# A change to a kernel

A Trainium2 kernel in raw Bass. Each change is traced through the code before it is run; then its result is given, and at the end why.

## The inputs

From the reference program:

~~~python
kernel_name = 'mk_sandwich_d4_jaxref_r8_2a1848'
~~~

The reference program's inputs, by name, type and shape:

~~~text
L0_attn_x: float32 [16, 256, 128]
L0_attn_v_first: float32 [8, 64, 128]
L0_attn_ln_pre_w: float32 [128]
L0_attn_ln_pre_b: float32 [128]
L0_attn_ln_attn_w: float32 [128]
L0_attn_ln_attn_b: float32 [128]
L0_attn_ln_ffn_w: float32 [128]
L0_attn_ln_ffn_b: float32 [128]
L0_attn_x_r: float32 [128]
L0_attn_x_w: float32 [128]
L0_attn_x_k: float32 [128]
L0_attn_x_v: float32 [128]
L0_attn_x_a: float32 [128]
L0_attn_x_g: float32 [128]
L0_attn_w0: float32 [128]
L0_attn_w1: float32 [128, 64]
L0_attn_w2: float32 [64, 128]
L0_attn_a0: float32 [128]
L0_attn_a1: float32 [128, 64]
L0_attn_a2: float32 [64, 128]
L0_attn_g1: float32 [128, 128]
L0_attn_g2: float32 [128, 128]
L0_attn_k_k: float32 [128]
L0_attn_k_a: float32 [128]
L0_attn_r_k: float32 [16, 8]
L0_attn_W_r: float32 [128, 128]
L0_attn_W_k: float32 [128, 128]
L0_attn_W_v: float32 [128, 128]
L0_attn_W_o: float32 [128, 128]
L0_attn_gn_w: float32 [128]
L0_attn_gn_b: float32 [128]
L0_attn_ffn_x_k: float32 [128]
L0_attn_W_ffn1: float32 [128, 512]
L0_attn_W_ffn2: float32 [512, 128]
L0_ffn_shared_w1: float32 [512, 128]
L0_ffn_shared_b1: float32 [512]
L0_ffn_shared_w2: float32 [128, 512]
L0_ffn_shared_b2: float32 [128]
L0_ffn_router_w: float32 [8, 128]
L0_ffn_router_b: float32 [8]
L0_ffn_spec_w1: float32 [8, 512, 128]
L0_ffn_spec_b1: float32 [8, 512]
L0_ffn_spec_w2: float32 [8, 128, 512]
L0_ffn_spec_b2: float32 [8, 128]
L1_attn_Wqkvg: float32 [512, 128]
L1_attn_bqkvg: float32 [512]
L1_attn_wave_frequency: float32 [16]
L1_attn_wave_damping: float32 [16]
L1_attn_wave_phase: float32 [16]
L1_attn_field_coupling: float32 [16, 16]
L1_attn_Wout: float32 [128, 128]
L1_attn_bout: float32 [128]
L1_ffn_wqkv: float32 [2, 128, 1536]
L1_ffn_q_scale: float32 [2, 64]
L1_ffn_k_scale: float32 [2, 64]
L1_ffn_wo: float32 [2, 512, 128]
L1_ffn_ln_g: float32 [2, 128]
L1_ffn_ln_b: float32 [2, 128]
L1_ffn_w1: float32 [2, 128, 682]
L1_ffn_b1: float32 [2, 682]
L1_ffn_w2: float32 [2, 341, 128]
L1_ffn_b2: float32 [2, 128]
L2_attn_W_in: float32 [128, 2320]
L2_attn_conv_w: float32 [256, 4]
L2_attn_conv_b: float32 [256]
L2_attn_delta_param: float32 [16]
L2_attn_W_gate: float32 [128, 256]
L2_attn_norm_w: float32 [256]
L2_attn_W_out: float32 [256, 128]
L2_ffn_gate_w: float32 [8, 128]
L2_ffn_w1: float32 [512, 8, 128]
L2_ffn_b1: float32 [8, 512]
L2_ffn_w2: float32 [128, 8, 512]
L2_ffn_b2: float32 [8, 128]
L3_attn_norm_scale: float32 [128]
L3_attn_w_in: float32 [128, 644]
L3_attn_conv_weight: float32 [4, 256]
L3_attn_conv_bias: float32 [256]
L3_attn_A_log: float32 [4]
L3_attn_dt_bias: float32 [4]
L3_attn_w_out: float32 [256, 128]
L3_ffn_ln1_weight: float32 [128]
L3_ffn_ln1_bias: float32 [128]
L3_ffn_ln2_weight: float32 [128]
L3_ffn_ln2_bias: float32 [128]
L3_ffn_qkv_weight: float32 [192, 128]
L3_ffn_proj_weight: float32 [128, 128]
L3_ffn_router_weight: float32 [128, 8]
L3_ffn_moe_w1: float32 [8, 128, 256]
L3_ffn_moe_w2: float32 [8, 256, 128]
~~~

## The kernel

This version passes the check below. Parts that the changes do not touch are left out, as marked.

~~~python
from contextlib import ExitStack
import numpy as np
import concourse.bass as bass
from concourse import mybir
F32 = mybir.dt.float32
BF16 = mybir.dt.bfloat16
ALU = mybir.AluOpType
ACT = mybir.ActivationFunctionType
AX = mybir.AxisListType
SEQS, SEQ, C = 16, 256, 128
P = 128
TILES = SEQS * SEQ // P
PAIRS = SEQS // 2
PT = 4
PN = PT * P
EPS = 1e-5
BIG = 1e30
class Core:
    def __init__(self, nc, ctx, dram):
        self.nc, self.ctx, self.dram = nc, ctx, dram
# ... lines 21 to 32 left out
        self.bank = [ctx.enter_context(nc.psum_tensor(f"bank{i}", [P, 512], F32)) for i in range(8)]
    def norm_buffers(self, name, rows, ctx=None):
        return [self.sb(f"{name}_parts", [P, rows, 6], ctx=ctx), self.sb(f"{name}_moments", [P, rows, 2], ctx=ctx),
                self.sb(f"{name}_rstd", [P, rows], ctx=ctx), self.sb(f"{name}_shifted", [P, rows], ctx=ctx)]
    def sb(self, name, shape, dtype=F32, ctx=None):
        return (ctx or self.ctx).enter_context(self.nc.sbuf_tensor(name, shape, dtype))
    def sem(self, name):
        handle = self.nc.alloc_semaphore(name)
        self.semaphores.append(handle)
        return handle
# ... lines 43 to 48 left out
        self.core, self.rows, self.eps = core, rows, eps
        self.parts, self.moments, self.rstd, self.shifted = buffers
# ... lines 51 to 73 left out
    def __init__(self, core, name, keep_rows, turned, last=False, bank=7):
        self.core, self.keep_rows, self.turned, self.last = core, keep_rows, turned, last
# ... lines 76 to 94 left out
        last = dve.tensor_tensor(x, x, core.branch[:], ALU.add)
# ... lines 96 to 132 left out
    nc, dram = core.nc, core.dram
# ... lines 134 to 228 left out
def moe_block(core, name, tail, shared, bias, normalised, chunks, capacity=None, source_t=None, base=None):
    nc, dram = core.nc, core.dram
    heads = EXPERTS + (1 if shared else 0)
# ... lines 232 to 234 left out
    with ExitStack() as ctx:
# ... lines 236 to 249 left out
        if capacity:
            earlier = core.sb(f"{name}_earlier", [P, P], ctx=ctx)
            ones = core.sb(f"{name}_ones", [P, P], ctx=ctx)
# ... lines 253 to 257 left out
        weights_in = core.sem(f"{name}_weights_in")
# ... lines 259 to 269 left out
        loads = 3 + (2 if bias else 0) + (1 if shared else 0) + (2 if capacity else 0)
# ... lines 271 to 282 left out
        def _(sp):
# ... lines 284 to 291 left out
            if capacity:
                sp.dma_start(earlier[:], dram["earlier"]).then_inc(weights_in, 16)
                sp.dma_start(ones[:], dram["ones"]).then_inc(weights_in, 16)
        @block.tensor
        def _(pe):
            pe.wait_ge(weights_in, 16 * loads)
# ... lines 298 to 361 left out
        def _(act):
            act.wait_ge(weights_in, 16 * loads)
            with act.Fori(0, PAIRS // 2) as m:
                for k in range(2):
                    act.wait_ge(logit_rows_up, m * 2 + k + 1)
                    act.wait_ge(logits_up, m * 2)
                    act.activation(logit_rows[:, k, :], rbank[k][0:EXPERTS, :], ACT.Identity,
                                   bias=router_b[:, 0:1] if shared else 0.0).then_inc(logit_rows_down, 1)
            act.wait_ge(exp_asked, 1)
            act.activation(weights[:], weights[:], ACT.Exp).then_inc(exp_done, 1)
            def pair(i, has_tail):
                for e in range(heads):
                    if (turn := slot_turn(i, e)) is not None:
                        act.wait_ge(out_up, turn)
                    for f in range(chunks):
                        n = e * chunks + f
                        act.wait_ge(hidden_up, i * per_pair + n + 1)
                        act.activation(hid[:, e % 2, f, :], hbank[n % 4][:], ACT.Gelu_apprx_tanh,
                                       bias=b1[:, n:n + 1] if bias else 0.0).then_inc(hidden_done, 1)
# ... lines 381 to 396 left out
        def _(dve):
# ... lines 398 to 405 left out
            if capacity:
                dve.sem_inc(picks_ready, 1)
                dve.wait_ge(weights_in, 16 * loads)
# ... lines 409 to 460 left out
class TurnedNorm:
    def __init__(self, core, name, ctx, bank, eps=None):
        self.core, self.bank = core, bank
        self.norm = Norm(core, name, PT, core.eps if eps is None else eps, core.norm_buffers(name, PT, ctx))
        self.rows = core.sb(f"{name}_rows", [P, PT, C], ctx=ctx)
        self.rows_ready, self.turned = core.sem(f"{name}_rows_ready"), core.sem(f"{name}_turned")
# ... lines 467 to 470 left out
    def dve_rows(self, dve, i, row_of):
        dve.wait_ge(self.turned, i)
# ... lines 473 to 475 left out
    def pe(self, pe, i):
# ... lines 477 to 480 left out
        last.then_inc(self.turned, 1)
    def act(self, act, i, out, scale, shift):
        act.wait_ge(self.turned, i + 1)
        return act.activation(out, self.bank[:], ACT.Identity, bias=shift, scale=scale).then_inc(self.taken, 1)
def attention_over_sequences(core):
    nc, dram = core.nc, core.dram
    HEADS, GROUPS, HD = 16, 4, 8
    PER = HEADS // GROUPS
    GW = (PER + 2) * HD
    LAGS = SEQS
    SCALE = float(1.0 / np.sqrt(HD).astype(np.float32))
    with ExitStack() as ctx:
        qkv = core.sb("attn_qkv", [P, TILES, GROUPS * GW], ctx=ctx)
        scores = core.sb("attn_scores", [P, TILES * HEADS, LAGS], ctx=ctx)
# ... lines 495 to 503 left out
        weights_in = core.sem("attn_weights_in")
# ... lines 505 to 558 left out
        with ExitStack() as inner:
# ... lines 560 to 598 left out
            def _(act):
                act.wait_ge(exp_asked, 1)
                act.activation(scores[:], scores[:], ACT.Exp).then_inc(exp_done, 1)
# ... lines 602 to 648 left out
        with ExitStack() as inner:
# ... lines 650 to 656 left out
            def _(dve):
                share_rows = share[:].rearrange("p (t h) -> p t h", h=HEADS)
                def scale(i):
# ... lines 660 to 721 left out
class Rms(Norm):
# ... lines 723 to 731 left out
    def scale(self, dve, turn, out_of, row_of):
# ... lines 733 to 736 left out
def ssm_block(core, name, tail, heads, mamba):
    nc, dram = core.nc, core.dram
    INNER, STATE, TAPS = 2 * C, 64, 4
# ... lines 740 to 742 left out
    bc_items = 2 if mamba else 2 * heads * STATE // P
    units = 2 * heads
    SPAN = 3 * P
    items = ([("turn_in", 0)] if mamba else []) + [("x", c) for c in range(CH)] + [("dt", 0)]
    bc_order = list(range(bc_items)) if mamba else [*range(bc_items // 2, bc_items), *range(bc_items // 2)]
    items += [("bc", b) for b in bc_order] + [("gate", g) for g in range(2)]
# ... lines 749 to 755 left out
    tail_at = (0, 2, 4, 6) if mamba else (1, 4, 7, 10)
    with ExitStack() as ctx:
        sb = lambda n, shape, dtype=F32: core.sb(f"{name}_{n}", shape, dtype, ctx=ctx)
        sem = lambda n: core.sem(f"{name}_{n}")
        wx, wdt = sb("wx", [P, INNER]), sb("wdt", [P, heads])
        wbc, wgate = sb("wbc", [P, bc_items, P if not mamba else STATE]), sb("wgate", [P, INNER])
# ... lines 762 to 768 stand in the diff
            x_rows = sb("x_rows", [P, PT, INNER])
# ... lines 770 to 776 stand in the diff
        gate = sb("gate", [P, PT, INNER])
        raw, bent, delta, logs, cum = (sb(n, [heads, PN]) for n in ("raw", "bent", "delta", "logs", "cum"))
        ones_dt = sb("ones_dt", [heads, SEQ])
        part16, parts = sb("part16", [heads, PN], BF16), sb("parts", [96, PN], BF16)
        decay, mixer = sb("decay", [P, 2, SPAN]), sb("mixer", [P, 2, SPAN])
# ... lines 782 to 785 left out
        if mamba:
            dt_rows, scores = sb("dt_rows", [P, PT, heads]), sb("scores", [P, SPAN])
# ... lines 788 to 796 left out
            rms = Rms(core, f"{name}_rms", PT, rms_eps, core.norm_buffers(f"{name}_rms", PT, ctx))
        weights_in, ready = sem("weights_in"), sem("ready")
        up = sem("work_up")
        down = [sem("work_down_even"), sem("work_down_odd")]
        padded_ready, conv_ready, x_bent = sem("padded_ready"), sem("conv_ready"), sem("x_bent")
# ... lines 802 to 813 stand in the diff
                w, i = late_items.index((kind, n)), i + 1
                if not (isinstance(i, int) and i == PAIRS):
                    w += LATE_AT
            elif isinstance(i, int) and i == 0:
                w = first_items.index((kind, n))
# ... lines 819 to 821 left out
            return i * W - len(late_items) + w, w % 2, i * (W // 2) - 1 + w // 2
        def wait_up(eng, i, kind, n):
            eng.wait_ge(up, place(i, kind, n)[0] + 1)
        @block.sync
        def _(sp):
# ... lines 827 to 834 stand in the diff
            pool.memset(ones_dt[:], 1.0)
            pool.memset(parts[:], 0.0)
            pool.memset(padded[:], 0.0)
            if not mamba:
# ... lines 839 to 860 left out
        def _(pe):
            pe.wait_ge(weights_in, 16 * loads)
            pe.wait_ge(folded, 1)
            source = in_rows[:]
            def run_item(i, kind, n):
                _, side, before = place(i, kind, n)
                if not (isinstance(before, int) and before < 1):
# ... lines 868 to 879 left out
                elif kind == "bc":
                    rows = STATE if mamba else P
# ... lines 882 to 919 left out
                last.then_inc(up, 1)
            def late_of(i):
                for kind, n in late_items:
                    run_item(i, kind, n)
# ... lines 924 to 961 stand in the diff
                    if h == 0 and not (isinstance(i, int) and j == 0):
                        pe.wait_ge(y_taken, i * 2 + j)
                    m = mixer[:, u % 2, :]
                    if not mamba:
                        c, k = divmod(h, EACH)
                        x = [x_wide[:, 2 * j + t, c, k * P:(k + 1) * P] for t in range(2)]
                        pe.matmul(ybank[:, c * SEQ:(c + 1) * SEQ], x[0], m[:, 0:SEQ], start=(k == 0), stop=False)
                        pe.matmul(ybank[:, c * SEQ + P:(c + 1) * SEQ], x[1], m[:, SEQ:SPAN], start=False,
                                  stop=(k == EACH - 1)).then_inc(y_up, 1)
                        return
                    at = [slice(t * INNER + h * HD, t * INNER + (h + 1) * HD) for t in range(2)]
# ... lines 973 to 975 left out
                    pe.matmul(ybank[:, at[1]], m[:, SEQ:SPAN], x[1], start=False, stop=True).then_inc(y_up, 1)
                if not mamba:
                    pe.wait_ge(staged, i + 1)
                for w, (kind, n) in enumerate(first_items[:-1]):
                    if w == LATE_AT and has_late:
                        late_of(i - 1)
                    item(kind, n)
                pe.wait_ge(parts_ready, i + 1)
# ... lines 984 to 993 stand in the diff
                    if u == tail_at[3] and has_late and tail.turned:
                        tail.pe(pe, i - 1)
            pair(0, False)
            with pe.Fori(1, PAIRS) as i:
                pair(i, True)
            late_of(PAIRS - 1)
            if tail.turned:
                tail.pe(pe, PAIRS - 1)
        @block.scalar
        def _(act):
            act.wait_ge(weights_in, 16 * loads)
# ... lines 1005 to 1007 left out
            if mamba:
                act.activation(head_cols[:, 1:2], head_cols[:, 1:2], ACT.Exp).then_inc(soft_ready, 1)
            def pair(i, has_late):
                def take(kind, n):
                    if has_late and (kind, n) == first_items[LATE_AT]:
# ... lines 1013 to 1016 left out
                if mamba:
                    bank, sign = take("turn_in", 0)
                    act.activation(in_t[:], bank[:], ACT.Identity, scale=cols[:, 0:1]).then_inc(sign, 1)
                for c in range(CH):
                    bank, sign = take("x", c)
                    act.wait_ge(conv_ready, i * CH)
                    ins = act.activation(padded[:, c, :, TAPS - 1:], bank[:].rearrange("p (j t) -> p j t", j=2),
                                         ACT.Identity)
                    ins.then_inc(sign, 1)
                act.drain()
                act.sem_inc(padded_ready, 1)
                bank, sign = take("dt", 0)
                act.wait_ge(parts_ready, i)
                act.activation(raw[:], bank[0:heads, :], ACT.Identity).then_inc(sign, 1)
                act.drain()
                act.activation(bent[:], raw[:], ACT.Abs, bias=head_cols[:, 0:1])
# ... lines 1033 to 1035 left out
                act.activation(bent[:], bent[:], ACT.Exp, scale=-1.0)
                act.drain()
                act.activation(bent[:], bent[:], ACT.Ln, bias=1.0)
                act.drain()
                act.sem_inc(raw_ready, 1)
                for b in bc_order:
                    if not mamba and b < bc_items // 2 and b % 2:
                        continue
                    bank, sign = take("bc", b)
                    rows = STATE if mamba else P
                    if b == bc_order[0]:
                        act.wait_ge(scores_up, i * (2 if mamba else units))
                    if mamba:
                        act.activation(bc[0:rows, b, :], bank[0:rows, :], ACT.Identity).then_inc(sign, 1)
# ... lines 1050 to 1060 stand in the diff
                    act.activation(gate[:].rearrange("p t c -> p (t c)")[:, g * PN:(g + 1) * PN], bank[:],
                                   ACT.Silu if mamba else ACT.Sigmoid).then_inc(sign, 1)
                for c in range(CH):
# ... lines 1064 to 1080 stand in the diff
            def late_of(i):
                turned_y(i, 1)
                if not mamba:
                    act.drain()
                    act.sem_inc(summed, 1)
# ... lines 1086 to 1102 left out
            pair(0, False)
            with act.Fori(1, PAIRS) as i:
                pair(i, True)
            late_of(PAIRS - 1)
            if tail.turned:
# ... lines 1108 to 1115 stand in the diff
                dve.wait_ge(soft_ready, 1)
                dve.tensor_scalar(head_cols[:, 1:2], head_cols[:, 1:2], -1.0, None, ALU.mult)
            else:
                for c in range(CH):
                    dve.tensor_scalar(wout[:, c, :], wout[:, c, :], cols[:, c:c + 1], None, ALU.mult)
            dve.drain()
            dve.sem_inc(folded, 1)
            def used(i):
                if not (isinstance(i, int) and i == 0):
                    wait_up(dve, i - 1, "turn_x", CH - 1)
            def take_gated(i, j):
                dve.wait_ge(y_up, i * units + (j + 1) * heads)
# ... lines 1128 to 1131 left out
                else:
                    at = slice(j * SEQ, (j + 1) * SEQ)
# ... lines 1134 to 1138 left out
            def take_out(i):
# ... lines 1140 to 1142 left out
                else:
                    rms.scale(dve, i, lambda r: core.branch[:, r, :], lambda r: core.branch[:, r, :])
                dve.drain()
            def pair(i, has_late):
                if mamba:
                    rms.find_moments(dve, lambda r: core.normed[:, i * PT + r, :])
                    used(i)
                    rms.scale(dve, i, lambda r: scaled[:, r, :],
# ... lines 1151 to 1154 left out
                if has_late:
                    take_gated(i - 1, 1)
                dve.wait_ge(padded_ready, i + 1)
                for k in range(TAPS):
                    for c in range(CH):
                        tap = taps[:, c, k:k + 1]
                        shifted = padded[:, c, :, k:k + SEQ]
                        if k == 0:
                            ins = dve.tensor_scalar(conv[:, c], shifted, tap, taps[:, c, TAPS:TAPS + 1],
                                                    ALU.mult, ALU.add)
                        else:
                            ins = dve.scalar_tensor_tensor(conv[:, c], shifted, tap, conv[:, c], ALU.mult, ALU.add)
                        if k == TAPS - 1:
                            ins.then_inc(conv_ready, 1)
                    dve.drain()
                dve.wait_ge(raw_ready, i + 1)
                dve.wait_ge(y_up, i * units)
# ... lines 1172 to 1180 left out
                for j in range(2):
                    at = slice(j * SEQ, (j + 1) * SEQ)
                    dve.tensor_tensor_scan(cum[:, at], ones_dt[:], logs[:, at], 0.0, ALU.mult, ALU.add)
                dve.drain()
                for part in range(3):
                    dve.tensor_copy(part16[:], cum[:])
                    dve.drain()
                    dve.tensor_copy(parts[32 * part:32 * part + heads, :], part16[:])
                    if part < 2:
# ... lines 1190 to 1198 left out
                if not mamba:
                    dve.wait_ge(scores_up, i * units)
                    for b in range(1, bc_items // 2, 2):
                        _, w, _ = place(i, "bc", b)
                        wait_up(dve, i, "bc", b)
                        dve.tensor_copy(b_rows[:, b, :], work[w][:]).then_inc(down[w], 1)
                for c in range(CH):
# ... lines 1206 to 1210 left out
                    if mamba:
                        for t in range(PT):
                            each = heads // CH
                            ins = dve.tensor_tensor(out[:, t].rearrange("p (h d) -> p h d", d=HD),
                                                    bank[:, t].rearrange("p (h d) -> p h d", d=HD),
                                                    dt_rows[:, t, c * each:(c + 1) * each].unsqueeze(2).broadcast_to(
                                                        [P, each, HD]), ALU.mult)
                    else:
                        out = x_wide[:, :, c].rearrange("p t (h k) -> p t h k", k=P + HD)[:, :, :, 0:HD]
                        ins = dve.tensor_copy(out, bank.rearrange("p t (h d) -> p t h d", d=HD))
                    ins.then_inc(down[w], 1)
                for u in range(units):
                    j, h = divmod(u, heads)
                    n = i * units + u
                    if not mamba:
                        dve.wait_ge(scores_up, n + 1)
# ... lines 1227 to 1233 stand in the diff
                    dve.wait_ge(decay_done, n + 1)
# ... lines 1235 to 1244 stand in the diff
                        if u == tail_at[0]:
                            take_out(i - 1)
                            tail.dve_branch(dve, i - 1)
                        elif u == tail_at[1]:
                            tail.dve_stream(dve, i - 1)
                        elif u == tail_at[2]:
# ... lines 1251 to 1257 left out
def local_layer(core, layer, tail):
    nc, dram = core.nc, core.dram
    name = f"local{layer}"
    HEADS, HD = 8, 64
    INNER = HEADS * HD
    CH = INNER // P
    HID = int(C * 4 * 2 / 3)
    FC = -(-HID // P)
    HALF = C // 2
    WINDOWS = SEQ // 64
# ... lines 1268 to 1273 left out
    def live(s):
        return not isinstance(s, int) or 0 <= s < SEQS
    def frame_items(s):
        return [[item for item in slot if live(s + ahead_of[item])] for slot in frame_slots]
    def frame_base(s):
        if isinstance(s, int):
# ... lines 1280 to 1288 left out
    def occurs(kind, step):
        return not isinstance(step, int) or 0 <= step - pairs_back[kind] < PAIRS
    def items_at(items, step):
        return [kind for kind in items if occurs(kind, step)]
    def taken_before(items, step):
        if isinstance(step, int):
# ... lines 1295 to 1303 left out
    with ExitStack() as ctx:
        sb = lambda n, shape, dtype=F32: core.sb(f"{name}_{n}", shape, dtype, ctx=ctx)
        sem = lambda n: core.sem(f"{name}_{n}")
# ... lines 1307 to 1310 left out
        ident16, masks = sb("ident16", [P, P], BF16), sb("masks", [P, WINDOWS * P], BF16)
# ... lines 1312 to 1327 left out
        weights_in, tables_ready = sem("weights_in"), sem("tables_ready")
# ... lines 1329 to 1333 left out
        scores_up, peaked, exp_done, probs_done = sem("scores_up"), sem("peaked"), sem("exp_done"), sem("probs_done")
# ... lines 1335 to 1340 left out
        loads = 9
# ... lines 1342 to 1369 left out
        def _(sp):
            for to, what in ((wqkv, "wqkv"), (wo, "wo"), (w1, "w1"), (w2, "w2"), (cols, "cols")):
                sp.dma_start(to[:], dram[f"{name}_{what}"]).then_inc(weights_in, 16)
# ... lines 1373 to 1375 left out
            sp.dma_start(ident16[:], dram["identity16"]).then_inc(weights_in, 16)
            sp.dma_start(masks[:], dram["window"]).then_inc(weights_in, 16)
        @block.tensor
        def _(pe):
            pe.wait_ge(weights_in, 16 * loads)
            def item(s, j, what):
# ... lines 1382 to 1386 left out
                if what[0] in "mv":
                    m = int(what[1])
                    t, part = (m, 2) if what[0] == "v" else divmod(m, 2)
# ... lines 1390 to 1392 left out
                else:
                    t, part = divmod(int(what[1]), 2)
                    pe.wait_ge(rotated, of * 4 + 2 * t + part + 1)
# ... lines 1396 to 1399 left out
            def scores(i, u):
# ... lines 1401 to 1414 left out
                last.then_inc(scores_up, 1)
# ... lines 1416 to 1507 left out
        def _(act):
            act.wait_ge(weights_in, 16 * loads)
            act.wait_ge(tables_ready, 1)
            def take(s, j, what):
# ... lines 1512 to 1515 left out
                if what[0] == "v":
                    t = int(what[1])
                    low = slice(64, P) if t == 0 else slice(0, 64)
# ... lines 1519 to 1523 left out
                elif what[0] == "m":
                    m = int(what[1])
                    t, part = divmod(m, 2)
# ... lines 1527 to 1533 left out
                else:
                    t = int(what[1]) // 2
                    rows = bank[:].rearrange("p (c w k) -> p c w k", c=CH, w=2)
                    for half in range(2):
                        low = slice(half * HD, (half + 1) * HD)
# ... lines 1539 to 1543 left out
            def probabilities(i, u):
# ... lines 1545 to 1547 left out
                for w in range(WINDOWS):
                    last = act.activation(probs[:, u % 2, w, :], sbank[u % 2][:, w * P:(w + 1) * P], ACT.Exp,
                                          bias=peak[:, u % 2, w:w + 1], accum_out=total[:, u % 2, w:w + 1])
# ... lines 1551 to 1554 left out
            def take_mixed(i, u):
# ... lines 1556 to 1558 left out
                for half in range(2):
                    low = slice(half * HD, (half + 1) * HD)
# ... lines 1561 to 1564 left out
            def late(step, u, point):
# ... lines 1566 to 1578 left out
                if kind == "turn_z":
                    act.activation(z_t[:], bank[:], ACT.Identity, bias=cols[:, 1:2],
                                   scale=cols[:, 0:1]).then_inc(down, 1)
# ... lines 1582 to 1584 left out
                else:
                    c = int(kind[1])
                    k = widths[c]
                    act.activation(bent[0:k, c, :], bank[0:k, :], ACT.Identity,
                                   bias=cols[0:k, 2 + FC + c:3 + FC + c]).then_inc(down, 1)
# ... lines 1590 to 1630 left out
        def _(pool):
# ... lines 1632 to 1634 left out
            def other_half(s, j, m):
                t, part = divmod(m, 2)
# ... lines 1637 to 1639 left out
                pool.tensor_tensor(
                    turned_part[:, m % 2, :].rearrange("p (h s d) -> p h s d", s=2, d=HD // 2), rows,
                    sines.broadcast_to([P, HEADS, 2, HD // 2]), ALU.mult).then_inc(part_ready, 1)
            def scale(s, j, m):
                pool.wait_ge(sized, s * 4 + m + 1)
                part = size[:, j, m // 2, m % 2, :]
                pool.tensor_tensor(part, part, half_powers[:], ALU.pow).then_inc(scaled, 1)
# ... lines 1647 to 1678 left out
        def _(dve):
# ... lines 1680 to 1682 left out
            dve.wait_ge(weights_in, 16 * loads)
# ... lines 1684 to 1694 left out
            def sum_squares(s, j, m):
                dve.wait_ge(squared, s * 4 + m + 1)
                part = size[:, j, m // 2, m % 2, :]
                dve.tensor_reduce(part, squares[:, m % 2, :].rearrange("p (h d) -> p h d", d=HD), AX.X, ALU.add)
                dve.drain()
                dve.tensor_scalar(part, part, 1e-24, None, ALU.max).then_inc(sized, 1)
            def rotate(s, j, m):
                t, part = divmod(m, 2)
# ... lines 1703 to 1713 left out
            def peak_of(i, u):
                dve.wait_ge(scores_up, i * UNITS + u + 1)
# ... lines 1716 to 1804 left out
def wave_block(core, tail):
    nc, dram = core.nc, core.dram
    name = "wave"
    HEADS = 16
# ... lines 1809 to 1815 left out
    with ExitStack() as ctx:
        sb = lambda n, shape, dtype=F32: core.sb(f"{name}_{n}", shape, dtype, ctx=ctx)
        sem = lambda n: core.sem(f"{name}_{n}")
# ... lines 1819 to 1821 left out
        spread, same = sb("spread", [HEADS, P]), sb("same", [P, P])
# ... lines 1823 to 1832 left out
        weights_in, params_in = sem("weights_in"), sem("params_in")
# ... lines 1834 to 1839 left out
        staged_ready, turned, wave_t_ready = sem("staged_ready"), sem("turned"), sem("wave_t_ready")
        coupled, mixed_ready, out_up, out_taken = sem("coupled"), sem("mixed_ready"), sem("out_up"), sem("out_taken")
        loads = 6
# ... lines 1843 to 1852 left out
        def _(sp):
# ... lines 1854 to 1856 left out
            for to, what in ((w, "w"), (cols, "cols"), (spread, "spread"), (same, "same"), (wout, "wout"),
                             (bout, "bout")):
                sp.dma_start(to[:], dram[f"wave_{what}"]).then_inc(weights_in, 16)
# ... lines 1860 to 1865 left out
        def _(act):
# ... lines 1867 to 1871 left out
            act.activation(stat[:, 0:1], stat[:, 0:1], ACT.Ln, bias=1.0).then_inc(exp_done, 1)
# ... lines 1873 to 1878 left out
            act.wait_ge(weights_in, 16 * loads)
            with act.Fori(0, PAIRS) as i:
                for part in range(2):
                    act.wait_ge(up, i * 4 + part + 1)
# ... lines 1883 to 1898 left out
            def pair(i, has_tail, has_next):
                act.wait_ge(turned, i + 1)
# ... lines 1901 to 1912 left out
        def _(pe):
            pe.wait_ge(weights_in, 16 * loads)
# ... lines 1915 to 1941 left out
            def pair(i, has_tail):
# ... lines 1943 to 1946 left out
                last.then_inc(turned, 1)
# ... lines 1948 to 1970 left out
        def _(dve):
# ... lines 1972 to 2003 left out
            dve.tensor_copy(coupling_wide[:], coupling[:].unsqueeze(2).broadcast_to([HEADS, HEADS, HD])).then_inc(
# ... lines 2005 to 2011 left out
            dve.wait_ge(weights_in, 16 * loads)
# ... lines 2013 to 2066 left out
    nc, dram = core.nc, core.dram
# ... lines 2068 to 2080 left out
        sb = lambda n, shape, dtype=F32, c=ctx: core.sb(f"{name}_{n}", shape, dtype, ctx=c)
        sem = lambda n: core.sem(f"{name}_{n}")
        heads = sb("heads", [P, 3, P])
# ... lines 2084 to 2093 left out
def rwkv_arrays(core, sem, heads, heads_in, kept, arrays, GROUPS, HALF, DECAY):
    nc, dram = core.nc, core.dram
    name = "rwkv"
    with ExitStack() as inner:
# ... lines 2098 to 2100 left out
        rows, pre_rows = attn.rows, isb("pre_rows", [P, 2, C])
        cols = isb("cols", [P, 13])
        wide = isb("wide", [P, 5, C])
        low = isb("low", [P, 2, C // 2])
# ... lines 2105 to 2110 left out
        decay = [isb(f"decay{s}", [P, PN]) for s in range(2)]
# ... lines 2112 to 2119 left out
        weights_in = sem("weights_in")
# ... lines 2121 to 2149 left out
        def _(sp):
            sp.dma_start(heads[:], dram["rwkv_heads"]).then_inc(heads_in, 16)
            for to, what in ((cols, "cols"), (wide, "wide"), (low, "low"), (high, "high")):
                sp.dma_start(to[:], dram[f"rwkv_{what}"]).then_inc(weights_in, 16)
# ... lines 2154 to 2169 left out
        def _(pe):
# ... lines 2171 to 2180 left out
            def pair(i, s, has_last=True, has_next=True):
                pe.wait_ge(mix_ready, i + 1)
                for w, kind in enumerate(items):
# ... lines 2184 to 2197 left out
                    else:
                        part = ("r", "k", "v", "g1").index(kind)
# ... lines 2200 to 2219 left out
        def _(act):
# ... lines 2221 to 2226 left out
            def pair(i):
# ... lines 2228 to 2274 left out
                act.activation(lengths[:], lengths[:], ACT.Exp, scale=-0.5).then_inc(lengths_ready, 1)
# ... lines 2276 to 2408 left out
def rwkv_scan(core, sem, arrays, mixed_out, out_sent, x_back, x_dram):
# ... lines 2410 to 2415 left out
    CK = 8
    BLOCKS = STEPS // CK
    OUT = 4
    with ExitStack() as inner:
# ... lines 2420 to 2434 left out
        def _(act):
            def stage(m):
# ... lines 2437 to 2443 left out
                def spread(out, array):
                    for h in range(PH):
                        act.activation(out[:, :, h * HD * HD:(h + 1) * HD * HD].rearrange("p c (i j) -> p c i j", j=HD),
                                       array[:, h * HD:(h + 1) * HD, :].rearrange("p j c -> p c j").unsqueeze(2)
                                       .broadcast_to([P, CK, HD, HD]), ACT.Identity)
# ... lines 2449 to 2472 left out
        def _(sp):
            for o in range(BLOCKS // OUT):
                sp.wait_ge(taken, (o + 1) * OUT)
                width = OUT * 2 * CK
# ... lines 2477 to 2480 left out
            for half in out_sent:
                sp.wait_ge(half, 16 * (BLOCKS // OUT // 2))
# ... lines 2483 to 2524 left out
        def _(pool):
            def add(c, slot, k):
# ... lines 2527 to 2532 left out
                pool.tensor_tensor(out.rearrange("p (a i) j -> p a i j", i=HD),
                                   v.rearrange("p (a i) o -> p a i o", i=HD).broadcast_to(shape),
                                   key.broadcast_to(shape), ALU.mult).then_inc(added_ready, 1)
# ... lines 2536 to 2579 left out
def rwkv_out(core, tail, heads, kept, mixed_out, x_back):
    nc, dram = core.nc, core.dram
    name = "rwkv"
    HC = 4
    with ExitStack() as inner:
# ... lines 2585 to 2590 left out
        spread, gated = isb("spread", [P, PN]), isb("gated", [P, PN])
        padded, delta, mix = isb("padded2", [P, 2, SEQ + 1]), isb("delta2", [P, 2, SEQ]), isb("mix2", [P, 2, SEQ])
        relu, hidden = isb("relu", [P, HC, PN]), isb("hidden", [P, HC, PN])
        weights_in, own_in, gate_in = sem2(core, "weights_in"), sem2(core, "own_in"), sem2(core, "gate_in")
# ... lines 2595 to 2603 left out
        def _(sp):
            for to, what in ((cols, "out_cols"), (wo, "wo"), (w1, "w1"), (w2, "w2")):
                sp.dma_start(to[:], dram[f"rwkv_{what}"]).then_inc(weights_in, 16)
# ... lines 2607 to 2616 left out
        def _(pe):
# ... lines 2618 to 2622 left out
            def variance(i):
                pe.wait_ge(squared, i + 1)
                pe.matmul(core.bank[0][:], heads[:, 2, :], spread[:], start=True, stop=True).then_inc(spread_up, 1)
# ... lines 2626 to 2662 left out
        def _(act):
            act.wait_ge(weights_in, 64)
            def square(i):
                act.wait_ge(centred_ready, i + 1)
                act.activation(spread[:], extra[:], ACT.Square).then_inc(squared, 1)
# ... lines 2668 to 2670 left out
                act.activation(spread[:], spread[:], ACT.Exp, scale=-0.5).then_inc(rooted, 1)
            def pair(i, has_tail, has_next=True):
# ... lines 2673 to 2680 left out
                for f in range(HC):
                    act.wait_ge(hidden_up, i * HC + f + 1)
                    act.activation(relu[:, f, :], core.bank[2 + f][:], ACT.Relu).then_inc(relu_done, 1)
# ... lines 2684 to 2777 left out
def build(nc, dram, out, blocks=("rwkv", "moe0", "wave", "local", "ssm", "moe2", "mamba", "attn3")):
    with ExitStack() as ctx:
# ... lines 2780 to 2793 left out
        if "local" in blocks:
            local_layer(core, 0, None)
            core.end_of_block()
            local_layer(core, 1, Tail(core, "local1", keep_rows=False, turned=True))
            core.end_of_block()
        if "ssm" in blocks:
            ssm_block(core, "ssm", Tail(core, "ssm", keep_rows=False, turned=True), 16, False)
            core.end_of_block()
        if "moe2" in blocks:
            moe_block(core, "moe2", Tail(core, "moe2", keep_rows=True, turned=False), shared=False, bias=True,
                      normalised=False, chunks=4)
            core.end_of_block()
        if "mamba" in blocks:
            ssm_block(core, "mamba", Tail(core, "mamba", keep_rows=True, turned=False), 4, True)
            core.end_of_block()
        if "attn3" in blocks:
            attention_over_sequences(core)
            core.end_of_block()
            moe_block(core, "moe3", Tail(core, "moe3", keep_rows=False, turned=False, last=True), shared=False,
                      bias=False, normalised=True, chunks=2, capacity=capacity, base=core.normed)
# ... lines 2814 to 2820 left out
def arrange(inputs):
# ... lines 2822 to 2824 left out
    out = {
        "identity": np.eye(P, dtype=np.float32),
        "earlier": (t[:, None] < t[None, :]).astype(np.float32),
        "ones": np.ones((P, P), np.float32),
# ... lines 2829 to 2846 left out
    def columns(*names):
        return np.stack([a[n].reshape(-1) for n in names], axis=1)
# ... lines 2849 to 2851 left out
    def ssm(name, w_in, wx, wbc, wgate, wdt, w_out, taps, conv_b, heads, cols, head_cols):
# ... lines 2853 to 2855 left out
        out[f"{name}_wout"] = w_out.reshape(inner // P, P, C).transpose(1, 0, 2)
        out[f"{name}_taps"] = np.concatenate([taps, conv_b[:, None]], axis=1).reshape(inner // P, P, 5).transpose(1, 0, 2)
        out[f"{name}_cols"], out[f"{name}_head_cols"] = cols, head_cols
        row = np.arange(96)
        mine = ((row % 32)[:, None] == np.arange(heads)[None, :])
# ... lines 2861 to 2867 stand in the diff
        np.stack([a["L2_attn_delta_param"]] * 2, axis=1))
    w_in, ns = a["L3_attn_w_in"], a["L3_attn_norm_scale"]
    ssm("mamba", w_in, slice(256, 512), w_in[:, 516:644].reshape(P, 2, 64), w_in[:, 0:256], slice(512, 516),
        a["L3_attn_w_out"], a["L3_attn_conv_weight"].T, a["L3_attn_conv_bias"], 4, np.stack([ns, ns], axis=1),
        np.stack([a["L3_attn_dt_bias"], a["L3_attn_A_log"]], axis=1))
    hd, f32 = 64, np.float32
    half = np.arange(0, hd, 2, dtype=f32)
    pos = np.arange(SEQ, dtype=f32)
    freqs = pos[:, None] * (f32(1.0) / f32(10000.0) ** (half / f32(hd)))[None, :]
    freqs = np.concatenate([freqs, freqs], axis=1)
    base = (half + f32(0.4 * hd)) / f32(1.4 * hd)
    scale = base[None, :] ** ((pos - SEQ // 2) / f32(32.0))[:, None]
    scale = np.concatenate([scale, scale], axis=1)
    sign = np.where(np.arange(hd) < hd // 2, f32(-1.0), f32(1.0))
    tabs = np.stack([np.stack([np.cos(freqs) * scale * f32(8.0), np.sin(freqs) * sign * scale * f32(8.0)]),
                     np.stack([np.cos(freqs) / scale, np.sin(freqs) * sign / scale])])
    out["rotary"] = tabs.reshape(2, 2, 2, P, hd).transpose(3, 0, 2, 1, 4).astype(f32)
    gaps = []
    for w, (low, high) in enumerate(((0, 1), (0, 1), (2, 1), (2, 3))):
        key = np.concatenate([64 * low + np.arange(64), 64 * high + np.arange(64)])
        gaps.append((64 * w + t % 64)[:, None] - key[None, :])
    gap = np.concatenate(gaps, axis=1)
    out["window"] = np.where((gap >= 0) & (gap <= 64), 0.0, -BIG).astype(bf16)
    hid = a["L1_ffn_w2"].shape[1]
    fc = -(-hid // P)
    def padded(v):
        return np.concatenate([v, np.zeros((*v.shape[:-1], fc * P - hid), v.dtype)], axis=-1)
    for l in range(2):
# ... lines 2896 to 2898 left out
        both = np.stack([padded(w1[:, :hid]), padded(w1[:, hid:])])
        out[f"local{l}_w1"] = both.reshape(2, C, fc, P).transpose(1, 2, 0, 3)
        out[f"local{l}_w2"] = padded(a["L1_ffn_w2"][l].T).reshape(C, fc, P).transpose(2, 1, 0)
        out[f"local{l}_cols"] = np.concatenate(
            [a["L1_ffn_ln_g"][l][:, None], a["L1_ffn_ln_b"][l][:, None], padded(b1[:hid]).reshape(fc, P).T,
             padded(b1[hid:]).reshape(fc, P).T, a["L1_ffn_b2"][l][:, None]], axis=1)
        own = np.stack([a["L1_ffn_q_scale"][l], a["L1_ffn_k_scale"][l]])
        other = np.concatenate([own[:, hd // 2:], own[:, :hd // 2]], axis=1)
        out[f"local{l}_scales"] = np.stack([own, other], axis=1).reshape(-1)
    out["wave_params"] = np.stack([a["L1_attn_wave_frequency"], a["L1_attn_wave_damping"],
                                   a["L1_attn_wave_phase"], a["L1_attn_wave_phase"]], axis=1)
    out["wave_time"] = np.broadcast_to(pos[None], (16, SEQ))
# ... lines 2911 to 2915 left out
    out["wave_spread"] = (np.arange(16)[:, None] == head[None, :]).astype(f32)
    out["wave_same"] = (channel[:, None] == channel[None, :]).astype(f32)
# ... lines 2918 to 2921 left out
    out["rwkv_wide"] = np.stack([L("W_r"), L("W_k"), L("W_v"), L("g1"), L("g2")], axis=1)
    out["rwkv_low"] = np.stack([L("w1"), L("a1")], axis=1)
    out["rwkv_high"] = np.stack([L("w2"), L("a2")], axis=1)
    same_head = (head[:, None] == head[None, :]).astype(f32)
    out["rwkv_heads"] = np.stack([same_head, np.where(same_head > 0, L("r_k").reshape(-1)[:, None], f32(0.0)),
                                  np.where(same_head > 0, f32(0.125), f32(0.0))], axis=1)
    out["rwkv_out_cols"] = np.concatenate(
        [columns("L0_attn_ln_ffn_w", "L0_attn_ln_ffn_b", "L0_attn_ffn_x_k", "L0_attn_gn_w"), np.full((C, 1), 0.00064, f32)],
        axis=1)
# ... lines 2931 to 2939 left out
    arrays, dram = {}, {}
    for name, array in arrange(inputs).items():
        arrays[f"in_{name}_dram"] = array
        dram[name] = nc.dram_tensor(f"in_{name}_dram", array.shape, mybir.dt.from_np(array.dtype),
                                    kind="ExternalInput").ap()
# ... lines 2945 to 2948 left out
~~~

## The check

Each version is built for the chip and then run in the instruction-level simulator with its race detector on. The run must end, and the outputs must be finite and agree with the reference within bounds. A version can fail by a data race, a semaphore race, a deadlock, NaN or inf, wrong values, a read of memory that it has not written, or a refusal by the build. The simulator fills memory that was never written with NaN and refuses most reads of bytes that still belong to an earlier tile.

## Change 1, to the kernel above

~~~diff
--- before.py
+++ after.py
@@ -762,7 +762,8 @@
         wout, taps, cols = sb("wout", [P, CH, C]), sb("taps", [P, CH, TAPS + 1]), sb("cols", [P, CH])
         head_cols = sb("head_cols", [heads, 2])
         pick, unpick = sb("pick", [96, heads, P], BF16), sb("unpick", [96, heads], BF16)
-        ident16, future = sb("ident16", [P, P], BF16), sb("future", [P, P], BF16)
+        causal, shifts = sb("causal", [P, 3, P]), sb("shifts", [P, PT, heads])
+        falls, fall_done = sb("falls", [P, 2, SPAN]), sem("fall_done")
         padded = sb("padded", [P, CH, 2, SEQ + TAPS - 1])
         conv = sb("conv", [P, CH, 2, SEQ])
         if mamba:
@@ -770,7 +771,7 @@
             bc = sb("bc", [P, bc_items, PN])
         else:
             x_wide = sb("x_wide", [P, PT, CH, EACH * (P + HD)])
-            b_rows, c_rows = sb("b_rows", [P, bc_items // 2, PN]), sb("c_rows", [P, 2, bc_items // 2, PN])
+            b_rows, c_rows = sb("b_rows", [P, bc_items // 2, PN]), sb("c_rows", [P, bc_items // 2, PN])
             squares, sums, shares = sb("squares", [P, CH, 2, SEQ]), sb("sums", [P, PT]), sb("shares", [P, PT])
             ones_col = sb("ones_col", [P, 1])
             summed = sem("summed")
@@ -802,12 +803,13 @@
         raw_ready, soft_ready, parts_ready = sem("raw_ready"), sem("soft_ready"), sem("parts_ready")
         delta_ready = sem("delta_ready")
         decay_up, decay_done = sem("decay_up"), sem("decay_done")
+        shifts_up, shifts_taken = sem("shifts_up"), sem("shifts_taken")
         scores_up, scores_taken = sem("scores_up"), sem("scores_taken")
         mixer_done, y_up, y_taken = sem("mixer_done"), sem("y_up"), sem("y_taken")
         out_stored = sem("out_stored")
         gated_ready, folded, squared = sem("gated_ready"), sem("folded"), sem("squared")
         dbank, gbank, ybank, work = core.bank[0:2], core.bank[2:4], core.bank[4], core.bank[5:7]
-        loads = 12
+        loads = 11
         block = ctx.enter_context(nc.Block())
         def place(i, kind, n):
             if (kind, n) in late_items:
@@ -827,8 +829,7 @@
             for to, what in ((wx, "wx"), (wdt, "wdt"), (wbc, "wbc"), (wgate, "wgate"), (wout, "wout"), (taps, "taps"),
                              (cols, "cols"), (head_cols, "head_cols"), (pick, "pick"), (unpick, "unpick"),):
                 sp.dma_start(to[:], dram[f"{name}_{what}"]).then_inc(weights_in, 16)
-            sp.dma_start(ident16[:], dram["identity16"]).then_inc(weights_in, 16)
-            sp.dma_start(future[:], dram["future"]).then_inc(weights_in, 16)
+            sp.dma_start(causal[:], dram["causal"]).then_inc(weights_in, 16)
         @block.gpsimd
         def _(pool):
             pool.memset(rms_eps[:], 1e-6 if mamba else 1.1920928955078125e-07)
@@ -924,38 +925,42 @@
             def pair(i, has_late):
                 def item(kind, n):
                     run_item(i, kind, n)
-                def unit(u):
+                def spread(u):
                     j, h = divmod(u, heads)
                     n = i * units + u
+                    if not (isinstance(i, int) and u < 2):
+                        pe.wait_ge(fall_done, n - 1)
+                    if u == 1:
+                        pe.wait_ge(shifts_taken, i + 1)
+                    pe.matmul(dbank[u % 2][:, 0:SEQ], pick[:, h, :], parts[:, j * SEQ:(j + 1) * SEQ], start=True,
+                              stop=True).then_inc(decay_up, 1)
+                def score(j, b, c, gb):
                     s = [j * SEQ, j * SEQ + P]
-                    bank = dbank[u % 2]
-                    if not (isinstance(i, int) and u < 2):
-                        pe.wait_ge(decay_done, n - 1)
-                    for col, rows, width in ((0, s[0], SEQ), (SEQ, s[1], P)):
-                        pe.matmul(bank[:, col:col + width], pick[:, h, :], parts[:, rows:rows + width],
-                                  start=True, stop=False)
-                        pe.matmul(bank[:, col:col + width], parts[:, rows:rows + P],
-                                  unpick[:, h:h + 1].broadcast_to([96, width]), start=False, stop=False)
-                        last = pe.matmul(bank[:, col:col + P], ident16[:], future[:], start=False, stop=True)
-                    last.then_inc(decay_up, 1)
-                    if mamba and h:
-                        return
-                    if mamba:
-                        b, c = bc[0:STATE, 0, :], bc[0:STATE, 1, :]
-                        turn_no = i * 2 + j
-                        skip = isinstance(i, int) and j < 1
-                        need = turn_no
-                        gb = gbank[0]
-                    else:
-                        b, c = b_rows[:, h // 2, :], c_rows[:, h % 2, h // 2, :]
-                        skip = isinstance(i, int) and u < 2
-                        need = n - 1
-                        gb = gbank[u % 2]
-                    if not skip:
-                        pe.wait_ge(scores_taken, need)
                     pe.matmul(gb[:, 0:SEQ], b[:, s[0]:s[0] + P], c[:, s[0]:s[0] + SEQ], start=True, stop=True)
                     pe.matmul(gb[:, SEQ:SPAN], b[:, s[1]:s[1] + P], c[:, s[1]:s[1] + P], start=True,
                               stop=True).then_inc(scores_up, 1)
+                def unit(u):
+                    spread(u)
+                    if u % heads:
+                        return
+                    turn_no = i * 2 + u // heads
+                    if not (isinstance(i, int) and u < heads):
+                        pe.wait_ge(scores_taken, turn_no)
+                    score(u // heads, bc[0:STATE, 0, :], bc[0:STATE, 1, :], gbank[0])
+                def two_units(u):
+                    spread(u)
+                    spread(u + 1)
+                    j, h = divmod(u, heads)
+                    s = [j * SEQ, j * SEQ + P]
+                    for part, (to, rows, width) in enumerate(((0, s[0], SEQ), (SEQ, s[1], P))):
+                        for k in range(2):
+                            if part == 0 and not (isinstance(i, int) and u < 2):
+                                pe.wait_ge(scores_taken, i * units + u + k - 1)
+                            low = slice(k * STATE, (k + 1) * STATE)
+                            last = pe.matmul(gbank[k][:, to:to + width], b_rows[low, h // 2, rows:rows + P],
+                                             c_rows[low, h // 2, rows:rows + width], start=True, stop=True)
+                            if part:
+                                last.then_inc(scores_up, 1)
                 def mix(u):
                     j, h = divmod(u, heads)
                     pe.wait_ge(mixer_done, i * units + u + 1)
@@ -984,10 +989,21 @@
                 for kind, n in first_items[-3:-1]:
                     _, side, before = place(i, kind, n)
                     pe.wait_ge(down[side], before + 1)
-                unit(0)
+                if not (isinstance(i, int) and i == 0):
+                    pe.wait_ge(fall_done, i * units)
+                for t in range(PT):
+                    last = pe.matmul(dbank[1][:, t * heads:(t + 1) * heads], parts[:, t * P:(t + 1) * P], unpick[:],
+                                     start=True, stop=True)
+                last.then_inc(shifts_up, 1)
+                if mamba:
+                    unit(0)
+                else:
+                    two_units(0)
                 for u in range(units):
-                    if u + 1 < units:
+                    if mamba and u + 1 < units:
                         unit(u + 1)
+                    if not mamba and u % 2 == 0 and u + 2 < units:
+                        two_units(u + 2)
                     if u == heads + (0 if mamba else 3):
                         item("turn_y", 0)
                     mix(u)
@@ -1050,11 +1066,7 @@
                     elif b < bc_items // 2:
                         act.activation(b_rows[:, b, :], bank[:], ACT.Identity).then_inc(sign, 1)
                     else:
-                        for half in range(2):
-                            low = slice(half * STATE, (half + 1) * STATE)
-                            act.activation(c_rows[low, half, b - bc_items // 2, :], bank[low, :], ACT.Identity)
-                        act.drain()
-                        act.sem_inc(sign, 1)
+                        act.activation(c_rows[:, b - bc_items // 2, :], bank[:], ACT.Identity).then_inc(sign, 1)
                 for g in range(2):
                     bank, sign = take("gate", g)
                     act.wait_ge(y_taken, 2 * i)
@@ -1064,17 +1076,33 @@
                     act.wait_ge(conv_ready, i * CH + c + 1)
                     flat = conv[:, c].rearrange("p j t -> p (j t)")
                     act.activation(flat, flat, ACT.Silu).then_inc(x_bent, 1)
+                act.wait_ge(shifts_up, i + 1)
+                act.activation(shifts[:].rearrange("p t h -> p (t h)"), dbank[1][:, 0:PT * heads], ACT.Identity,
+                               scale=-1.0)
+                act.drain()
+                act.sem_inc(shifts_taken, 1)
+                def fall(u):
+                    j, h = divmod(u, heads)
+                    act.wait_ge(decay_up, i * units + u + 1)
+                    act.activation(falls[:, u % 2, 0:SEQ], dbank[u % 2][:, 0:SEQ], ACT.Relu, scale=-1.0,
+                                   bias=shifts[:, 2 * j, h:h + 1])
+                    act.activation(falls[:, u % 2, SEQ:SPAN], dbank[u % 2][:, P:SEQ], ACT.Relu, scale=-1.0,
+                                   bias=shifts[:, 2 * j + 1, h:h + 1]).then_inc(fall_done, 1)
+                fall(0)
+                act.drain()
                 for u in range(units):
                     n = i * units + u
-                    act.wait_ge(decay_up, n + 1)
+                    if u + 1 < units:
+                        fall(u + 1)
                     if not (isinstance(i, int) and u < 2):
                         act.wait_ge(mixer_done, n - 1)
-                    act.activation(decay[:, u % 2, :], dbank[u % 2][:, 0:SPAN], ACT.Exp).then_inc(decay_done, 1)
+                    act.activation(decay[:, u % 2, :], falls[:, u % 2, :], ACT.Exp, scale=-1.0).then_inc(decay_done, 1)
+                    act.drain()
                     if u == heads + 1 and not mamba:
                         square(i, 0)
                     if u == heads + (1 if mamba else 4):
                         turned_y(i, 0)
-                    if u == tail_at[3] and has_late and tail.turned:
+                    if u == tail_at[3] + (0 if mamba else 2) and has_late and tail.turned:
                         tail.act(act, i - 1)
                 if not mamba:
                     square(i, 1)
@@ -1108,8 +1136,6 @@
                 tail.act(act, PAIRS - 1)
         @block.vector
         def _(dve):
-            if not mamba:
-                dve.memset(c_rows[:], 0.0)
             dve.wait_ge(weights_in, 16 * loads)
             dve.wait_ge(ready, 1)
             if mamba:
@@ -1227,7 +1253,8 @@
                         scored = gbank[u % 2][:, 0:SPAN]
                     elif h == 0:
                         dve.wait_ge(scores_up, i * 2 + j + 1)
-                        dve.tensor_copy(scores[:], gbank[0][:, 0:SPAN]).then_inc(scores_taken, 1)
+                        dve.tensor_tensor(scores[:], gbank[0][:, 0:SPAN], causal[:].rearrange("p k t -> p (k t)"),
+                                          ALU.mult).then_inc(scores_taken, 1)
                         dve.drain()
                     if mamba:
                         scored = scores[:]
@@ -1235,10 +1262,12 @@
                     if u >= 2:
                         dve.wait_ge(y_up, n - 1)
                     ins = dve.tensor_tensor(mixer[:, u % 2, :], decay[:, u % 2, :], scored, ALU.mult)
-                    ins.then_inc(mixer_done, 1)
                     if not mamba:
                         dve.drain()
                         dve.sem_inc(scores_taken, 1)
+                        on_time = mixer[:, u % 2, :].rearrange("p (k t) -> p k t", t=P)[:, 0::2, :]
+                        ins = dve.tensor_tensor(on_time, on_time, causal[:, 0::2, :], ALU.mult)
+                    ins.then_inc(mixer_done, 1)
                     if u == heads - 1:
                         take_gated(i, 0)
                     if has_late:
@@ -2861,7 +2890,8 @@
         out[f"{name}_pick"] = np.broadcast_to(mine[:, :, None], (96, heads, P)).astype(bf16)
         out[f"{name}_unpick"] = (-mine.astype(np.float32)).astype(bf16)
     out["identity16"] = np.eye(P, dtype=bf16)
-    out["future"] = np.where(t[:, None] <= t[None, :], 0.0, -BIG).astype(bf16)
+    on_time = (t[:, None] <= t[None, :]).astype(np.float32)
+    out["causal"] = np.stack([on_time, np.ones((P, P), np.float32), on_time], axis=1)
     w_in, nw = a["L2_attn_W_in"], a["L2_attn_norm_w"]
     ssm("ssm", w_in, slice(0, 256), w_in[:, 256:2304].reshape(P, 16, P), a["L2_attn_W_gate"], slice(2304, 2320),
         a["L2_attn_W_out"], a["L2_attn_conv_w"], a["L2_attn_conv_b"], 16, nw.reshape(2, P).T,
~~~

### Trace

1. Hunks in order.
 - Buffers: `ident16`, `future` go; `causal` [128,3,128], `shifts` [128,4,heads], `falls` [128,2,384] and `fall_done` come. `c_rows` loses its half axis.
 - Semaphores `shifts_up`, `shifts_taken`; `loads` 12 to 11; one load in place of two.
 - PE: `unit` is split into `spread`, `score`, `two_units`; a shifts matmul goes into `dbank[1]`; the loop steps by two for ssm.
 - ACT: one copy per c item; a shifts copy; `fall` (Relu), then Exp from `falls`; `tail.act` moves by 2 for ssm.
 - DVE: the `c_rows` memset goes; mamba scores are multiplied by `causal`; the ssm mixer gets a second multiply, and `mixer_done` moves to it.
 - Host: `causal` replaces `future`.

2. Loads: the tuple `(wx, ... (unpick, "unpick"),)` holds 10 entries, plus `causal`, making 11 against `loads = 11`. `np.stack(..., axis=1)` of three [128,128] arrays gives [128,3,128] fp32, matching the buffer. `future` appears in no other printed line. Consistent.

3. Space: in ssm, `c_rows` falls from 32 KiB to 16 KiB, while causal 1536, falls 3072 and shifts 256 bytes come in. Mamba grows by 1536+3072+64-512 = 4160 bytes, but it has no `x_wide`, `b_rows` or `c_rows`. The total cannot be formed; growth is small.

4. Is the arithmetic the same? `unpick` is -mine, so `dbank[1][:, t*heads+h]` = -cum(s); the copy with `scale=-1.0` makes `shifts` = cum(s). `fall` gives relu(cum(s) - cum(t)). Cum falls over time, so for t>=s this is the positive gap, and Exp with scale -1 gives exp(cum(t)-cum(s)). For t<s it gives 1, to be masked. Columns 0:256 use bias block 2j. Columns 256:384 read `dbank[:, P:SEQ]`, the times 128..255, with block 2j+1. Right, and bounded by 1, so no inf arises.

5. Masks: slab blocks 0 and 2 are diagonal, block 1 is fully causal. `causal` is [on_time, ones, on_time]; ssm masks `0::2`, shapes [128,2,128] on both sides. Rows are s and columns t, with s<=t kept. Mamba masks the scores once per j, from PSUM plus one SBUF input, so only one tensor comes from PSUM. Legal.

6. The shifts matmuls: four `start=True` groups in one bank. Does a later start damage an earlier one? By the Trainium skill's PSUM page, the start clears bits, not data, and nothing accumulates here. The write waits `fall_done >= i*units`, hence after all reads of the previous pair. `spread(1)` waits `shifts_taken >= i+1`, which ACT raises after the copy and a drain. `spread(0)` uses `dbank[0]`. Closed.

7. `dbank` reuse: `spread(u)` waits `fall_done >= n-1`. At i=0, u=2 that is 1: unit 0's fall is finished. At i=3 of ssm, u=0, n=96: 95 falls cover unit 94, and the shifts wait already covered 96. The increment sits on the second Relu; ScalarE is strict FIFO, so the first Relu's read is over too.

8. `falls` on ACT: does Exp(u) read a Relu result with no drain between? Fall(0) is followed by `act.drain()`. In trip u, fall(u+1), Exp(u), drain; fall(u+1) is read by Exp(u+1) after that drain. Fall(u+1) overwrites the slot Exp(u-1) read, drained in trip u-1. Across pairs Exp(units-1) is drained as well. `shifts` is drained before its first bias read. Closed.

9. `decay` and `mixer`: Exp(u) waits `mixer_done >= n-1`, now raised after the second multiply of unit n-2, later than the decay read. The second multiply works in place after `dve.drain()`. PE's `mix` waits `mixer_done >= n+1`, so it sees the masked mixer. `scores_taken` rises after the drained first multiply, the only gbank read. Closed.

10. `two_units` scores: u is even, so h is even, b item h//2, half k = rows 64k..64k+63, matching the old halves. Without zero padding K is 64. Do different row tiles write one bank together? `gbank[k]` is only ever written from half k; parts 0 and 1 of one k share a row tile, and MATMULs complete in program order by the Trainium skill's tensor page. `scores_taken >= i*units+u+k-1` is the last unit on that bank: at u=2, values 1 and 2. `scores_up` rises twice, in unit order, after part 1.

11. `c_rows` handoff: one activation writes all 128 rows and increments `sign` on itself. The overwrite is guarded by `scores_up >= i*units`. The zeroed rows are no longer needed. Every row is written before reading, through PE's waits on `down[side]`.

12. Deadlock from running two ahead: PE at u=10 does `two_units(12)`, needing `scores_taken` up to 12, so DVE unit 11. That needs Exp(11), which follows fall(12), which needs `spread(12)`, issued first in the same call. `spread(13)` needs fall(11), met before. DVE unit 11 also needs `y_up >= n-1`, 10 within the pair, mix(9) included: issued.

13. Tail: `tail.pe` comes at PE u=10, after `two_units(12)`. With `tail.act` at ACT trip 10, Exp(11) would be stuck behind it. It now stands at 12: fall(13) needs `spread(13)`, already issued, and Exp(11) is past. Does DVE wait at unit 10 on the tail's turn? Lines 1251 to 1257 are left out; the printed lines show no such wait.

14. Turn_y, ssm: PE issues it at u=19; ACT waits for it after Exp(20). `two_units(20)` at u=18 needs DVE unit 19, hence Exp(19), before that point; fall(21) needs `spread(21)`, in the same call. `take_gated(i,0)` at DVE u=15 needs mix(15); PE's last call before it, `two_units(16)`, needs `scores_taken` 16, raised before `take_gated`. `square` at 17 depends on that finished take. `two_units(18)` needs unit 17, whose fall(18) has its spread there. Closed.

15. Mamba: ACT trip 5 needs fall(6), whose `unit(6)` PE issues at u=5, after turn_y at u=4; `spread(6)` needs fall(4), done. Last trip: ssm u=30 has u+2=32, no call; ACT u=31 makes no fall. Counts end at 32 each.

16. Weighing: no fault follows from the printed lines. The riskiest new access is the half-row score matmul into `gbank[k]` two units ahead, closed by the per-k `scores_taken` wait and the moved `tail.act`. Residual risk is in the unprinted tail lines and the builder's handling of the `0::2` slice. The forecast is a pass.

Verdict before the run: it passes the check (chance of passing: 80 in 100).

### Result

The version passed the check. It also gave the right result on a Trainium2 chip.

## Why change 1 passed

A near version produced NaN or inf:

~~~text
NonfiniteError: dt.float32@bank1_set:[[512, 128], [1, 256]]_acted has 33 nonfinite elements, 0.1007080078125%
~~~

From that version to this one (the hunks that bear on the fault; 3 others are left out):

~~~diff
--- before.py
+++ after.py
@@ -1077,17 +1078,25 @@
                     act.activation(flat, flat, ACT.Silu).then_inc(x_bent, 1)
                 act.wait_ge(shifts_up, i + 1)
-                act.activation(shifts[:].rearrange("p t h -> p (t h)"), dbank[1][:, 0:PT * heads], ACT.Identity)
+                act.activation(shifts[:].rearrange("p t h -> p (t h)"), dbank[1][:, 0:PT * heads], ACT.Identity,
+                               scale=-1.0)
                 act.drain()
                 act.sem_inc(shifts_taken, 1)
+                def fall(u):
+                    j, h = divmod(u, heads)
+                    act.wait_ge(decay_up, i * units + u + 1)
+                    act.activation(falls[:, u % 2, 0:SEQ], dbank[u % 2][:, 0:SEQ], ACT.Relu, scale=-1.0,
+                                   bias=shifts[:, 2 * j, h:h + 1])
+                    act.activation(falls[:, u % 2, SEQ:SPAN], dbank[u % 2][:, P:SEQ], ACT.Relu, scale=-1.0,
+                                   bias=shifts[:, 2 * j + 1, h:h + 1]).then_inc(fall_done, 1)
+                fall(0)
+                act.drain()
                 for u in range(units):
                     n = i * units + u
-                    j, h = divmod(u, heads)
-                    act.wait_ge(decay_up, n + 1)
+                    if u + 1 < units:
+                        fall(u + 1)
                     if not (isinstance(i, int) and u < 2):
                         act.wait_ge(mixer_done, n - 1)
-                    act.activation(decay[:, u % 2, 0:SEQ], dbank[u % 2][:, 0:SEQ], ACT.Exp,
-                                   bias=shifts[:, 2 * j, h:h + 1])
-                    act.activation(decay[:, u % 2, SEQ:SPAN], dbank[u % 2][:, P:SEQ], ACT.Exp,
-                                   bias=shifts[:, 2 * j + 1, h:h + 1]).then_inc(decay_done, 1)
+                    act.activation(decay[:, u % 2, :], falls[:, u % 2, :], ACT.Exp, scale=-1.0).then_inc(decay_done, 1)
+                    act.drain()
                     if u == heads + 1 and not mamba:
                         square(i, 0)
@@ -1253,5 +1262,5 @@
                     if u >= 2:
                         dve.wait_ge(y_up, n - 1)
-                    ins = dve.scalar_tensor_tensor(mixer[:, u % 2, :], decay[:, u % 2, :], 1.0, scored, ALU.min, ALU.mult)
+                    ins = dve.tensor_tensor(mixer[:, u % 2, :], decay[:, u % 2, :], scored, ALU.mult)
                     if not mamba:
                         dve.drain()
~~~

The place most easily broken is the exponent of the entries with t<s, which the tile (rows s, columns t) holds below its diagonal. The old kernel added `future` (-BIG) into `dbank` before the Exp; the change drops that term, so for t<s the value cum(t)-cum(s) has the wrong sign and can be large.

The line that keeps it right is the Relu in `fall`: `ACT.Relu, scale=-1.0, bias=shifts[:, 2 * j, h:h + 1]`, with `shifts` = cum(s). It yields max(0, cum(s)-cum(t)), and `ACT.Exp, scale=-1.0` of that is at most 1. The multiply by `causal` then removes the finite entries with t<s.

The near version applied `ACT.Exp` straight to `dbank[u % 2]` with the bias and clamped afterwards with `ALU.min` against 1.0 on VectorE. The clamp comes after the Exp has overflowed. The message names a nonfinite ScalarE result (`_acted`) read from `bank1`, which is `dbank[1]`, with 33 elements of a 256-wide access; that width fits the first Exp, `dbank[u % 2][:, 0:SEQ]`. Which entries overflowed is not printed, but they must have t<s: the old kernel took the Exp of the same differences for t>=s and passed. The deciding rule comes from the code's arithmetic together with the message: the bound must stand before the exponential.

The trace in hindsight. The forecast was right. Step 4 decided it: the Relu bounds the exponential by 1 before the mask of step 5 acts. Recounted, 10 tuple entries plus `causal` give 11 loads, and mamba's growth of 4160 bytes holds.

Step 12 recounts correctly: for u=12, k=1 the need is i*units+12, which unit 11 raises because units count from zero, and `y_up >= n-1` is 10 within the pair, which mix(9) completes. 

Steps 3 and 13 rested on left-out lines: the space total and the tail's turn on VectorE. The pass settles both for this build and simulator run; the reported chip run gave the right result.

To carry over. When an additive mask ahead of an exponential is replaced by a multiplicative one after it, check that the masked entries are bounded before the exponential, since a later minimum or multiply comes after the overflow.
